# A change to a kernel

A Trainium2 kernel in raw Bass. Each change is traced through the code before it is run; then its result is given, and at the end why.

## The inputs

From the reference program:

~~~python
kernel_name = 'mk_decoder_postln_d1_seqx_r4_e4b050'
~~~

The reference program's inputs, by name, type and shape:

~~~text
x: float32 [16, 128, 256]
ctx_1024: float32 [16, 128, 256]
L0_attn_Wq: float32 [256, 1024]
L0_attn_Wkv: float32 [256, 2048]
L0_attn_Wo: float32 [1024, 256]
L0_attn_bo: float32 [256]
L0_xattn_igate_kernel: float32 [768, 4]
L0_xattn_igate_bias: float32 [4]
L0_xattn_fgate_kernel: float32 [768, 4]
L0_xattn_fgate_bias: float32 [4]
L0_xattn_rms_scale: float32 [64]
L0_ffn_gamma: float32 [256]
L0_ffn_beta: float32 [256]
L0_ffn_Wr: float32 [256, 8]
L0_ffn_br: float32 [8]
L0_ffn_W1: float32 [8, 256, 1024]
L0_ffn_b1: float32 [8, 1024]
L0_ffn_W2: float32 [8, 1024, 256]
L0_ffn_b2: float32 [8, 256]
~~~

## The kernel

This version passes the check below. Parts that the changes do not touch are left out, as marked.

~~~python
from contextlib import ExitStack
import concourse.bass as bass
from concourse import mybir
F32 = mybir.dt.float32
F32R = mybir.dt.float32r
I32 = mybir.dt.int32
U32 = mybir.dt.uint32
ALU = mybir.AluOpType
ACT = mybir.ActivationFunctionType
AX = mybir.AxisListType
P = 128
LN_EPS = 1e-5
MLSTM_EPS = 1e-6
RMS_EPS = 1e-6
class Chain:
    def __init__(self, eng, sem):
        self.eng, self.sem, self.base, self.k = eng, sem, 0, 0
    def start(self, base):
        self.base, self.k = base, 0
    def link(self, ins):
        self.k += 1
        ins.then_inc(self.sem, 1)
        self.eng.wait_ge(self.sem, self.base + self.k)
def decoder_layer(nc, x, ctx, wq, wkv, wo, bo, ig_w, ig_b, fg_w, fg_b, rms, gamma, beta,
                  wr, br, w1, b1, w2, b2, out):
    B, S, D = x.shape
    INNER = wq.shape[1]
    HD = 64
    NH = INNER // HD
    KC = D // P
    PAIRS = B // 2
    STEPS = 4
    IC = INNER // P
    SCALE = float(HD) ** -0.5
    XH = ig_w.shape[1]
    E, _, F = w1.shape
    FC = F // P
    QUADS = B // 4
    N_TILES = (2 * B * S + E + E * (P - 1)) // P
    MAX_E_TILES = B * S // P + 1
    REGION = MAX_E_TILES * P
    N_ROWS = (E + 1) * REGION
    assert S == P and D == 2 * P and NH == 16 and XH == 4 and XH * HD == D and N_TILES % 2 == 0
    es = ExitStack()
    with es:
        def sb(name, shape, dt=F32):
            return es.enter_context(nc.sbuf_tensor(name, shape, dt))
        def sem(name):
            return es.enter_context(nc.semaphore(name))
# ... lines 50 to 52 left out
        def over(area, base, name, words):
            return nc.alloc_sbuf_tensor_at(name, [P, words], F32R, offset=base + area)
        W_WORDS = KC * F + FC * D
        arena_at = nc.sbuf_base
        arena = sb("arena", [P, 4 * W_WORDS])
        RING = 3
        DEPTH = 4
# ... lines 60 to 74 left out
        w_raw = sb("w_raw", [P, W_WORDS])
# ... lines 76 to 88 left out
        def carve(area, n):
            v = area[:, off[0]:off[0] + n]
            off[0] += n
            return v
# ... lines 93 to 114 left out
        AUG = P + 2
# ... lines 116 to 120 left out
        BH = B * XH
# ... lines 122 to 146 left out
        off[0] = 0
        yz, b2_sb, dterm = [carve(w_raw, D)[0:E, :] for _ in range(3)]
        ctx_aug = sb("ctx_aug", [P, 2, 2, KC, AUG])
        GR = 36
# ... lines 151 to 199 left out
        gmax_dram = nc.dram_tensor("gmax_dram", [PAIRS, XH, 2 * S], F32, kind="Internal").ap()
        xg_dram = nc.dram_tensor("xg_dram", [N_ROWS, D], F32, kind="Internal").ap()
        y_dram = nc.dram_tensor("y_dram", [N_TILES * P, D], F32, kind="Internal").ap()
# ... lines 203 to 209 left out
        banks = es.enter_context(nc.psum_tensor("bank", [P, 8 * 512], F32))
        bank = [banks[:, 512 * i:512 * (i + 1)] for i in range(8)]
        ps_ring = [*bank[0:6], bank[7]]
        ps_score = banks[:, 2 * 512:4 * 512]
        ps_pT = banks[:, 4 * 512:6 * 512]
        ps_oT = bank[6]
        ps_wo = bank[7]
        wgt_banks = (bank[0], bank[1], bank[2], bank[7])
        ident_ready = sem("ident_ready")
        x_loaded = sem("x_loaded")
# ... lines 220 to 244 left out
        dve_step = sem("dve_step")
# ... lines 246 to 306 left out
        b2_loaded = sem("b2_loaded")
        c_ready = sem("c_ready")
        csum_done = sem("csum_done")
        dterm_ready = sem("dterm_ready")
        wgtT_done = sem("wgtT_done")
        wgtT_copied = sem("wgtT_copied")
# ... lines 313 to 322 left out
        ZERO_ROWS = N_ROWS // P // (E + 1)
        LOOPED = N_TILES - 12
        BY_DVE = 3
        assert LOOPED % DEPTH == 0
        def fillers(i, s):
            def of(kind, p, *a):
                return [(kind, p, *a)] if 0 <= p < PAIRS else []
# ... lines 330 to 341 left out
        A, Y, Z = PAIRS - 3, PAIRS - 2, PAIRS - 1
        DRAIN = [("w", Z, 1, 0), ("C", Z), ("w", Z, 1, 1), ("T", Y), ("X", Z), ("U", Y, 0), ("G", Z), ("U", Y, 1), ("N", A),
                 ("L", A), ("B", Z), ("S", Z), ("T", Z), ("R", A), ("U", Z, 0), ("U", Z, 1), ("N", Y), ("L", Y), ("N", Z),
                 ("L", Z), ("R", Y), ("R", Z)]
        def u_of(p):
            return u2[p == Z]
        def step(s):
            return s // 2, s % 2
        FIRST = [("x", 0), ("q", 0, 0), ("k", 0, 0), ("q", 0, 1), ("k", 0, 1), ("v", 0, 0, 0)]
# ... lines 351 to 365 left out
        def ring(un):
            return [ps_ring[k] for k, _ in place[un]]
        def done(eng, un):
            eng.wait_ge(proj_done, ordinal[un] + 1)
        def read(eng, un):
            for k, n in place[un]:
                eng.wait_ge(ring_free[k], n + 1)
        block = es.enter_context(nc.Block())
        @block.sync
        def _(sp):
# ... lines 376 to 401 left out
            def clear_rows(k):
                sp.dma_start(xg_dram.rearrange("(p r) d -> p r d", p=P)[:, k * ZERO_ROWS:(k + 1) * ZERO_ROWS, :],
                             zeros[:, :].unsqueeze(1).broadcast_to([P, ZERO_ROWS, D])).then_inc(zeros_stored, 16)
            def clear_out(k):
                n = N_TILES // 2
                sp.dma_start(y_dram.rearrange("(p r) d -> p r d", p=P)[:, k * n:(k + 1) * n, :],
                             zeros[:, :].unsqueeze(1).broadcast_to([P, n, D])).then_inc(out_cleared, 16)
            def spread_maxima(p):
                sp.wait_ge(gmax_ready, p + 1)
                sp.dma_start(gmax_dram[p], gmax).then_inc(gmax_stored, 16)
                sp.wait_ge(gmax_stored, 16 * (p + 1))
                if p > 0:
                    done(sp, ("U", p - 1, 1))
                for b in range(2):
                    sp.dma_start(dec[:, b, :, :],
                                 gmax_dram[p:p + 1, :, b * S:(b + 1) * S].broadcast_to([P, XH, S]))\
                        .then_inc(mrep_loaded[b], 16)
# ... lines 419 to 438 left out
            def row_of(j):
                at = sp.value_load(tile_row[0:1, bass.ds(j, 1)], min_val=0, max_val=N_ROWS - P)
                return bass.ds(at, P)
# ... lines 442 to 447 left out
            def slots(j, z, more):
                if more:
                    rows = row_of(j + DEPTH)
                    sp.wait_ge(xgT_done, j + 1)
                    sp.dma_start(xg[z], xg_dram[rows, :]).then_inc(xg_loaded[z], 16)
                sp.wait_ge(y_copied, j + 1)
                sp.dma_start(y_dram[bass.ds(j * P, P), :], ysb[z]).then_inc(y_stored[z], 16)
# ... lines 455 to 457 left out
            for j in range(LOOPED, N_TILES):
                slots(j, j % DEPTH, j + DEPTH < N_TILES)
            for q in range(QUADS):
                sp.wait_ge(out_ready, q + 1)
                sp.wait_ge(out_scaled, q + 1)
                sp.dma_start(out[4 * q:4 * q + 4].rearrange("b s d -> s b d"), xres[:, 4 * q:4 * q + 4, :])\
                    .then_inc(stored, 16)
            sp.wait_ge(stored, 16 * QUADS)
        @block.gpsimd
        def _(pool):
# ... lines 468 to 478 left out
            pool.wait_ge(wo_rounded, 1)
            pool.tensor_tensor(wo_lo[:, :, :], wo_raw, wo_hi.bitcast(F32), ALU.subtract).then_inc(wo_split, 1)
            pool.wait_ge(wo_split, 1)
            for to, n, step_, base in ((em8, E, 1, -E), (first_row, E, REGION, 1), (iotile, N_TILES, 1, 0),
# ... lines 483 to 491 left out
            def load_raw(e, part):
                if part == 0:
                    pool.dma_start(w_raw[:, 0:KC * F].rearrange("p (c f) -> p c f", c=KC),
                                   w1[e].rearrange("(c p) f -> p c f", p=P)).then_inc(w_loaded[0], 16)
                else:
                    pool.dma_start(w_raw[:, KC * F:].rearrange("p (c n) -> p c n", c=FC),
                                   w2[e].rearrange("(c p) n -> p c n", p=P)).then_inc(w_loaded[1], 16)
            def load_bias(e):
                if e > 0:
                    pool.wait_ge(b1_loaded, 16 * e)
                pool.dma_start(b1_rep[:, e % RING, :], b1[e:e + 1, :].broadcast_to([P, F])).then_inc(b1_loaded, 16)
            def load_after_first(part):
                pool.wait_ge(w_split, part + 1)
                load_raw(1, part)
            def rest_of_second(part):
                n = (512, D)[part]
                both = w_ring[:, 1, part * W_WORDS:(part + 1) * W_WORDS].rearrange("p (g k n) -> p g k n", k=2, n=n)
                pool.wait_ge(w_rounded, part + 3)
                pool.tensor_tensor(both[:, :, 1, :], w_raw[:, part * KC * F:(part + 1) * KC * F]
                                   .rearrange("p (g n) -> p g n", n=n), both[:, :, 0, :].bitcast(F32), ALU.subtract)\
                    .then_inc(w_split, 1)
                pool.wait_ge(w_split, part + 3)
                load_raw(2, part)
            def split(e, part):
# ... lines 516 to 521 left out
                pool.wait_ge(w_rounded, 2 * e + part + 1)
                pool.tensor_tensor(both[:, :, 1, :], raw, both[:, :, 0, :].bitcast(F32), ALU.subtract)\
                    .then_inc(w_split, 1)
                if e + 1 < E:
                    pool.wait_ge(w_split, 2 * e + part + 1)
                    load_raw(e + 1, part)
            def rstd_of_pair(p):
                pool.wait_ge(var_ready, p + 1)
                pool.tensor_tensor(rstd[:, :], ve[:, :], neghalf[:, 0:2], ALU.pow).then_inc(rstd_ready, 1)
            def mask(p, b):
                pool.wait_ge(decay_done, 2 * p + b + 1)
                pool.affine_select(out=dec[:, b, :, :], in_=dec[:, b, :, :], compare_op=ALU.is_ge, fill=0.0, base=0,
                                   pattern=[[0, XH], [1, S]], channel_multiplier=-1).then_inc(masked, 1)
            def head_norm(p):
                pool.wait_ge(sumsq_ready, p + 1)
                pool.tensor_tensor(rsq[:, :], ssq[:, :], neghalf[:, 0:8], ALU.pow).then_inc(rsq_ready, 1)
            def both_norms(p):
                pool.wait_ge(var2_ready, p + 1)
                pool.tensor_tensor(rstd2[:, :], var2[:, :], neghalf[:, 0:4], ALU.pow).then_inc(rstd2_ready, 1)
            def scale_xn(p):
                xn2 = xn_all[:, 2 * p:2 * p + 2, :]
                pool.wait_ge(xn_normed, p + 1)
                pool.tensor_tensor(xn2, xn2, gamma_rep.unsqueeze(1).broadcast_to([P, 2, D]), ALU.mult)\
                    .then_inc(xn_scaled, 1)
                pool.wait_ge(xn_scaled, p + 1)
                pool.tensor_tensor(xn2, xn2, beta_rep.unsqueeze(1).broadcast_to([P, 2, D]), ALU.add)\
                    .then_inc(xn_ready, 1)
            def rstd_of(n):
                pool.wait_ge(var4_ready, n + 1)
                pool.tensor_tensor(rstd4[n % 2][:, :], ve4[n % 2][:, :], neghalf[:, 0:4], ALU.pow).then_inc(rstd4_ready, 1)
            def scatter(p):
                if p == 0:
                    pool.wait_ge(zeros_stored, 16 * (E + 1))
                pool.wait_ge(slot_ready, p + 1)
                for b in range(2 * p, 2 * p + 2):
                    for k in range(2):
                        pool.indirect_dma_start(xg_dram, bass.IndirectOffsetOnAxis(ap=slot[:, k, b:b + 1], axis=0),
                                                xn_all[:, b, :], None).then_inc(scattered, 16)
# ... lines 560 to 567 left out
                    if s == 0 and i >= 2:
                        mask(i - 2, 1)
                    if s == 0 and i >= 1:
                        rstd_of_pair(i - 1)
                    if (i, s) == (Z, 2):
                        done(pool, ("v", Z, 1, 1))
                        for part in range(2):
                            load_raw(0, part)
                    if s == 2 and i >= 2:
                        head_norm(i - 2)
                    if s == 3 and i >= 3:
                        scatter(i - 3)
                    if s == 3 and i >= 2:
                        both_norms(i - 2)
            for b in range(2):
                mask(Y, b)
            rstd_of_pair(Z)
            scale_xn(A)
            load_bias(0)
            load_bias(1)
            load_after_first(0)
            head_norm(Y)
            load_after_first(1)
            for b in range(2):
                mask(Z, b)
            scatter(A)
            both_norms(Y)
            head_norm(Z)
            scale_xn(Y)
            both_norms(Z)
            load_bias(2)
            scatter(Y)
            scatter(Z)
            pool.wait_ge(y_rows_ready, 1)
            for part in range(2):
                rest_of_second(part)
            for part in range(2):
                split(2, part)
            pool.wait_ge(route_ready, 1)
            stores = []
            for e in range(RING, E):
                if e == E - 1:
                    stores = [pool.value_load(stored_by[0:1, at:at + 1], min_val=16, max_val=16 * (N_TILES // DEPTH + 1))
                              for at in range(4 * DEPTH)]
                pool.wait_ge(y_done, pool.value_load(tile_end[0:1, e - RING:e - RING + 1], min_val=1, max_val=N_TILES))
                pool.sem_inc(pool_seen, 1)
                load_bias(e)
                for part in range(2):
                    split(e, part)
                if e == E - 3:
                    pool.tensor_tensor(xres[:, :, :], xres[:, :, :], xres[:, :, :], ALU.add).then_inc(input_doubled, 1)
            pool.wait_ge(w_split, 2 * E)
            pool.dma_start(b2_sb, b2).then_inc(b2_loaded, 16)
            def rows_stored(h, k):
                for z in range(DEPTH):
                    pool.wait_ge(y_stored[z], stores[(2 * h + k) * DEPTH + z])
                    pool.sem_inc(pool_seen, 1)
            def gather(k, b, landed):
                pool.indirect_dma_start(y_all[:, k, b, :], None, y_dram,
                                        bass.IndirectOffsetOnAxis(ap=y_row[:, k, b:b + 1], axis=0)).then_inc(landed, 16)
            def add_low(b):
                low = y_all[:, 0, b, :]
                pool.wait_ge(low_gathered[b % 4], 16 * (b // 4 + 1))
                pool.tensor_tensor(low, low, share[:, 0, b:b + 1].broadcast_to([P, D]), ALU.mult).then_inc(low_weighed, 1)
                pool.wait_ge(low_weighed, b - b // 4 + 1)
                pool.tensor_tensor(low, low, xres[:, b, :], ALU.add).then_inc(low_added, 1)
            pool.wait_ge(input_doubled, 1)
            for b in range(B):
                if b % 8 == 0:
                    rows_stored(b // 8, 0)
                gather(0, b, low_gathered[b % 4])
                if b >= 2 and (b - 2) % 4 != BY_DVE:
                    add_low(b - 2)
            add_low(B - 2)
            for b in range(B):
                if b % 8 == 0:
                    rows_stored(b // 8, 1)
                if b == 0:
                    pool.indirect_dma_start(yz, None, y_dram, bass.IndirectOffsetOnAxis(ap=zslot[:, 0:1], axis=0))\
                        .then_inc(z_gathered, 16)
                gather(1, b, gathered[b // 2])
            for q in range(QUADS):
                rstd_of(q)
            for z in range(DEPTH):
                pool.wait_ge(y_stored[z], 16 * (N_TILES // DEPTH + 1))
        @block.tensor
        def _(pe):
            def three(out, l_hi, l_lo, r_hi, r_lo, start, stop):
                pe.matmul(out, l_hi, r_hi, start=start, stop=False)
                pe.matmul(out, l_hi, r_lo, start=False, stop=False)
                return pe.matmul(out, l_lo, r_hi, start=False, stop=stop)
            def unit(un):
                kind, p, *a = un
                dst = ring(un)[0]
                if kind == "x":
                    pe.wait_ge(xs_loaded, 16 * (p + 1))
                    for c in range(KC):
                        for b in range(2):
                            last = pe.transpose(dst[:, (2 * c + b) * P:(2 * c + b + 1) * P], xs[:, b, c * P:(c + 1) * P],
                                                ident[:, :])
                elif kind in "qk":
                    g, = a
                    if g == 0:
                        read(pe, ("x", p))
                    if p == 0 and g % 2 == 0:
                        pe.wait_ge(attn_split, 3 * (g // 2) + "qk".index(kind) + 1)
                    hi, lo = (wq_hi, wq_lo) if kind == "q" else (wkv_hi, wkv_lo)
                    for j in range(2):
                        n = slice((2 * g + j) * P, (2 * g + j + 1) * P)
                        for c in range(KC):
                            last = three(dst[:, j * 2 * S:(j + 1) * 2 * S], hi[:, c, n], lo[:, c, n],
                                         xT_hi[p % 2][:, c, :], xT_lo[p % 2][:, c, :], c == 0, c == KC - 1)
                elif kind == "v":
                    b, half = a
                    if p == 0:
                        pe.wait_ge(attn_split, 3 * half + 3)
                    t, n = slice(b * S, (b + 1) * S), slice(INNER + half * 512, INNER + (half + 1) * 512)
                    for c in range(KC):
                        last = three(dst[:, :], xT_hi[p % 2][:, c, t], xT_lo[p % 2][:, c, t], wkv_hi[:, c, n], wkv_lo[:, c, n],
                                     c == 0, c == KC - 1)
                elif kind in "XC":
                    if kind == "X":
                        pe.wait_ge(x1_ready, p + 1)
                    else:
                        pe.wait_ge(ctx_loaded[p % 2], 32 * (p // 2 + 1))
                    for c in range(KC):
                        for b in range(2):
                            src = xres[:, 2 * p + b, c * P:(c + 1) * P] if kind == "X" else \
                                ctx_aug[:, p % 2, b, c, 1:P + 1]
                            last = pe.transpose(dst[:, (2 * c + b) * P:(2 * c + b + 1) * P], src, ident[:, :])
                elif kind == "G":
                    pe.wait_ge(gws_ready, 1)
                    if p < Z:
                        pe.wait_ge(wo_read, 2 * (p + 1))
                    read(pe, ("X", p))
                    read(pe, ("C", p))
                    for c in range(KC):
                        pe.matmul(dst[0:GR, 0:2 * S], gw[:, c, :], x1T[p % 2][:, c, :], start=c == 0, stop=False)
                    for c in range(KC):
                        last = pe.matmul(dst[0:GR, 0:2 * S], gws[:, c, :], ctxT[p % 2][:, c, :], start=False,
                                         stop=c == KC - 1)
                elif kind == "S":
                    pe.wait_ge(em_ready, p + 1)
                    for k, rows in enumerate((gdiff, cum)):
                        for b in range(2):
                            at = (2 * k + b) * XH
                            last = pe.transpose(dst[:, at:at + XH], rows[:, b * S:(b + 1) * S], ident[0:XH, 0:XH])
                elif kind == "T":
                    if p < Y:
                        pe.wait_ge(pT_copied, STEPS * (p + 2) + 1)
                    for c in range(KC):
                        for b in range(2):
                            for odd in range(2):
                                r = HD * odd
                                last = pe.matmul(ring(un)[odd][:, (2 * b + c) * S:(2 * b + c + 1) * S],
                                                 ctxT[p % 2][r:r + HD, c, b * S:(b + 1) * S],
                                                 x1T[p % 2][r:r + HD, c, b * S:(b + 1) * S], start=True, stop=True)
                elif kind == "B":
                    pe.wait_ge(gmax_ready, p + 1)
                    for h in range(XH):
                        at = h % 2 * 2 * S
                        last = pe.matmul(ring(un)[h // 2][:, at:at + 2 * S], ident[0:XH, h:h + 1].broadcast_to([XH, P]),
# ... lines 730 to 794 left out
            def run(part):
                for un in part:
                    if un[0] == "w":
                        out_proj(*un[1:])
                    else:
                        for k, n in place[un]:
                            if n > 0:
                                pe.wait_ge(ring_free[k], n)
                        unit(un)
            def weights_transposed(n):
                pe.wait_ge(probs_ready, n + 1)
                if n > 0:
                    pe.wait_ge(pT_copied, n)
                if n % STEPS == 1 and n // STEPS >= 2:
                    read(pe, ("T", n // STEPS - 2))
                for h in range(8):
                    last = pe.transpose(ps_pT[:, h * S:(h + 1) * S], probs[:, n % 2, h * S:(h + 1) * S], ident[:, :])
                last.then_inc(pT_done, 1)
# ... lines 813 to 825 left out
            def fill(n):
                for _ in range(n):
                    pe.matmul(bank[6][:, 0:P], ident[:, :], ident[:, :], start=True, stop=True)
            pe.wait_ge(ident_ready, 3)
            fill(4)
# ... lines 831 to 850 left out
            def slot_transposes(j, z):
                pe.wait_ge(xg_loaded[z], 4 * (j - z) + 16)
                for c in range(KC):
                    last = pe.transpose(bank[0][:, c * P:(c + 1) * P], xg[z][:, c * P:(c + 1) * P], ident[:, :])
                last.then_inc(xgT_done, 1)
            def hidden(j, par, half, e):
# ... lines 857 to 863 left out
                for c in range(KC):
                    f = 2 * (c * F + half * 512)
                    hi, lo = w_ring[:, z, f:f + 512], w_ring[:, z, f + 512:f + 1024]
                    pe.matmul(bank[1 + half][:, :], xgT_hi[:, par, c, :], hi, start=c == 0, stop=False)
                    pe.matmul(bank[1 + half][:, :], xgT_hi[:, par, c, :], lo, start=False, stop=False)
                    last = pe.matmul(bank[1 + half][:, :], xgT_lo[:, par, c, :], hi, start=False, stop=c == KC - 1)
                last.then_inc(hid_done, 1)
            def hidden_transposes(j, par):
                for half in range(2):
                    pe.wait_ge(hid_biased, 2 * j + half + 1)
                    for c in range(4):
                        f = (4 * half + c) * P
                        last = pe.transpose(bank[3 + half][:, c * P:(c + 1) * P], hid[par][:, f:f + P], ident[:, :])
                    last.then_inc(hidT_done, 1)
            def expert_of(j):
                return pe.value_load(tile_e[0:1, bass.ds(j, 1)], min_val=0, max_val=E - 1)
            def expert_out(j, par, e, look):
                z = e % RING
                y = bank[5 + par]
                found = None
                pe.wait_ge(w_split, 2 * e + 2)
# ... lines 885 to 896 left out
            def tile(j, z, ahead, e, e_next, look):
                par = z % 2
                if ahead >= 1:
                    hidden(j + 1, 1 - par, 0, e_next)
                hidden_transposes(j, par)
                if ahead >= 1:
                    hidden(j + 1, 1 - par, 1, e_next)
                if ahead >= 2:
                    pe.wait_ge(xgT_split, j + 2)
                    slot_transposes(j + 2, (z + 2) % DEPTH)
                return expert_out(j, par, e, look)
# ... lines 908 to 913 left out
            BODY = 8
# ... lines 915 to 921 left out
            for j in range(N_TILES - BODY, N_TILES):
                found = tile(j, j % DEPTH, min(2, N_TILES - 1 - j), e, e_next, j < N_TILES - 2)
                e, e_next = e_next, found
            for g in range(QUADS):
                for b in range(4):
                    last = pe.transpose(wgt_banks[g][0:E, b * S:(b + 1) * S], wgt[:, 4 * g + b, :], ident[:, :])
                last.then_inc(wgtT_done, 1)
            def part(b):
                at = (3, 4, 5, 6, 0, 1, 2, 7)[b % 8] * 512 + b // 8 * D
                return banks[:, at:at + D]
            pe.wait_ge(y_copied, N_TILES)
            pe.wait_ge(wgtT_copied, QUADS)
            pe.wait_ge(c_ready, 1)
            pe.matmul(bank[2][0:E, 0:D], ones[0:E, 0:E], dterm, start=True, stop=True).then_inc(csum_done, 1)
            pe.wait_ge(dterm_ready, 1)
            for b in range(B):
                if b >= 8:
                    pe.wait_ge(part_read, b - 7)
                pe.matmul(part(b), wgtT[:, b * S:(b + 1) * S], yz, start=True, stop=True).then_inc(part_done, 1)
        @block.scalar
        def _(act):
# ... lines 943 to 972 left out
            def copies(part):
                for un in part:
                    copy_unit(un)
            def exponentials(n, odd):
                if odd == 0:
                    act.wait_ge(max_ready, n + 1)
                for h in range(4 * odd, 4 * odd + 4):
                    last = nc.scalar.activation(probs[:, n % 2, h * S:(h + 1) * S], ps_score[:, h * S:(h + 1) * S],
                                                ACT.Exp, bias=negmx[:, n % 2, h:h + 1],
                                                accum_out=rsum[:, n % 2, h:h + 1])
                if odd == 1:
                    last.then_inc(exp_done, 1)
            def soft_gates(p):
                act.wait_ge(gates_read, p + 1)
                nc.scalar.activation(softp, gmax, ACT.Abs, bias=fb[:, 0:1]).then_inc(abs_done, 1)
                act.wait_ge(abs_done, p + 1)
                nc.scalar.activation(softp, softp, ACT.Exp, scale=-1.0).then_inc(expf_done, 1)
                act.wait_ge(expf_done, p + 1)
                nc.scalar.activation(softp, softp, ACT.Ln, bias=1.0).then_inc(lnf_done, 1)
            def exp_of_m(p):
                act.wait_ge(m_ready, p + 1)
                nc.scalar.activation(cum, cum, ACT.Exp, scale=-1.0).then_inc(em_ready, 1)
            def choice_exp(p):
                act.wait_ge(route_exp_in, p + 1)
                nc.scalar.activation(ex, logit, ACT.Exp).then_inc(route_exp_out, 1)
# ... lines 998 to 1010 left out
            def round_early(e, part):
                n = (512, D)[part]
                both = w_ring[:, e, part * W_WORDS:(part + 1) * W_WORDS].rearrange("p (g k n) -> p g k n", k=2, n=n)
                act.wait_ge(w_loaded[part], 16 * e + 16)
                nc.scalar.copy(both[:, :, 0, :], w_raw[:, part * KC * F:(part + 1) * KC * F]
                               .rearrange("p (g n) -> p g n", n=n)).then_inc(w_rounded, 1)
# ... lines 1017 to 1083 left out
            def round_xg(j, par):
                act.wait_ge(xgT_done, j + 1)
                nc.scalar.copy(xgT_hi[:, par, :, :], bank[0][:, 0:KC * P].rearrange("p (c t) -> p c t", c=KC))\
                    .then_inc(xgT_rounded, 1)
            def relu(j, par):
                for half in range(2):
                    act.wait_ge(hidT_done, 2 * j + half + 1)
                    nc.scalar.activation(hidT_hi[:, par, 4 * half:4 * half + 4, :],
                                         bank[3 + half][:, :].rearrange("p (c t) -> p c t", c=4), ACT.Relu)\
                        .then_inc(hidT_rounded, 1)
            act.wait_ge(scattered, 16 * 2 * B)
# ... lines 1095 to 1100 left out
            for j in range(LOOPED, N_TILES):
                relu(j, j % 2)
                if j + 2 < N_TILES:
                    round_xg(j + 2, j % 2)
            for g in range(QUADS):
                act.wait_ge(wgtT_done, g + 1)
                nc.scalar.copy(wgtT[:, 4 * g * S:4 * (g + 1) * S], wgt_banks[g][0:E, :]).then_inc(wgtT_copied, 1)
            for q in range(QUADS):
                act.wait_ge(shift_ready, q + 1)
                for b in range(1 if q < QUADS - 1 else 2, 4):
                    last = nc.scalar.activation(xres[:, 4 * q + b, :], y_all[:, 0, 4 * q + b, :], ACT.Identity,
                                                bias=shift4[q % 2][:, b:b + 1], scale=rstd4[q % 2][:, b:b + 1])
                last.then_inc(out_scaled, 1)
        @block.vector
        def _(dve):
            chain = Chain(dve, dve_step)
            chain.start(0)
            def maxima(n):
                dve.wait_ge(scores_done, n + 1)
                nc.vector.tensor_reduce(negmx[:, n % 2, :], ps_score.rearrange("p (h t) -> p h t", h=8), AX.X, ALU.max,
                                        negate=True).then_inc(max_ready, 1)
            def weights_of(n):
                dve.wait_ge(exp_done, n + 1)
                chain.link(nc.vector.reciprocal(rinv[:, n % 2, :], rsum[:, n % 2, :]))
                p = probs[:, n % 2, :].rearrange("p (h t) -> p h t", h=8)
                nc.vector.tensor_tensor(p, p, rinv[:, n % 2, :].unsqueeze(2).broadcast_to([P, 8, S]), ALU.mult)\
                    .then_inc(probs_ready, 1)
            def rest_x(p):
                dve.wait_ge(x_rounded, p + 1)
                un = ("x", p)
                dve.tensor_tensor(xT_lo[p % 2][:, :, :], ring(un)[0].rearrange("p (c t) -> p c t", c=KC),
                                  xT_hi[p % 2][:, :, :].bitcast(F32), ALU.subtract).then_inc(ring_free[place[un][0][0]], 1)
            def rest_o(n):
                half, b = step(n % STEPS)
                dve.wait_ge(oT_rounded, n + 1)
                hi, lo = (t[:, b, 4 * half:4 * half + 4, :] for t in (oT_hi, oT_lo))
                dve.tensor_tensor(lo, ps_oT.rearrange("p (c t) -> p c t", c=4), hi.bitcast(F32), ALU.subtract)\
                    .then_inc(oT_split, 1)
            def read_wo(i, b):
                dve.wait_ge(wo_done, 2 * i + b + 1)
                nc.vector.tensor_tensor(yln[:, b, :], ps_wo[:, 0:D], bo_rep[:, :], ALU.add).then_inc(wo_read, 1)
            def moments(i):
                dve.wait_ge(wo_read, 2 * i + 2)
                for b in range(2):
                    last = nc.vector.tensor_tensor(yln[:, b, :], yln[:, b, :], xres[:, 2 * i + b, :], ALU.add)
                chain.link(last)
                for b in range(2):
                    last = nc.vector.bn_stats(stats[:, b, :], yln[:, b, :])
                chain.link(last)
                for b in range(2):
                    last = nc.vector.bn_aggr(mv[:, b, :], stats[:, b, :])
                chain.link(last)
                nc.vector.tensor_scalar(ve[:, :], mv[:, :, 1], LN_EPS, None, ALU.add).then_inc(var_ready, 1)
            def normalise(i):
                dve.wait_ge(rstd_ready, i + 1)
                for b in range(2):
                    last = nc.vector.tensor_scalar(xres[:, 2 * i + b, :], yln[:, b, :], mv[:, b, 0:1],
                                                   rstd[:, b:b + 1], ALU.subtract, ALU.mult)
                last.then_inc(x1_ready, 1)
            def read_gates(p):
                un = ("G", p)
                done(dve, un)
                if p > 0:
                    dve.wait_ge(gmax_stored, 16 * p)
                dve.tensor_scalar(gdiff, ring(un)[0][0:XH, 0:2 * S], ib[:, 0:1], None, ALU.add)
                dve.tensor_copy(gmax, ring(un)[0][32:32 + XH, 0:2 * S]).then_inc(gates_read, 1)
                dve.wait_ge(gates_read, p + 1)
                dve.sem_inc(ring_free[place[un][0][0]], 1)
            def gate_sums(p):
                dve.wait_ge(lnf_done, p + 1)
                chain.link(dve.tensor_scalar(gmax, gmax, fb[:, 0:1], 0.0, ALU.add, ALU.min))
                for b in range(2):
                    t = slice(b * S, (b + 1) * S)
                    last = dve.tensor_tensor_scan(cum[:, t], gmax[:, t], softp[:, t], 0.0, ALU.add, ALU.subtract)
                chain.link(last)
                chain.link(dve.tensor_tensor(gdiff, gdiff, cum, ALU.subtract))
                for b in range(2):
                    t = slice(b * S, (b + 1) * S)
# ... lines 1179 to 1182 left out
            def weigh(p):
                un = ("T", p)
                done(dve, un)
                dve.wait_ge(masked, 2 * p + 2)
                for odd in range(2):
                    to = dec[:, :, :, :].rearrange("p b (c z) t -> p b c z t", z=2)[:, :, :, odd, :]
                    dve.scalar_tensor_tensor(to, ring(un)[odd][:, :].rearrange("p (b c t) -> p b c t", b=2, c=2),
                                             float(HD) ** -0.5, to, ALU.mult, ALU.mult)\
                        .then_inc(ring_free[place[un][odd][0]], 1)
# ... lines 1192 to 1226 left out
            def both_norms(p):
                dve.wait_ge(rstd2_ready, p + 1)
                chain.link(dve.tensor_tensor(rboth[:, :], rstd2[:, 0:2], rstd2[:, 2:4], ALU.mult))
                for b in range(2):
                    last = dve.tensor_scalar(xn_all[:, 2 * p + b, :], xres[:, 2 * p + b, :], mv2[:, b, 0:1],
                                             rboth[:, b:b + 1], ALU.subtract, ALU.mult)
                if p < Z:
                    last.then_inc(xn_normed, 1)
# ... lines 1235 to 1240 left out
                for b in range(2):
                    last = dve.tensor_scalar(xres[:, 2 * p + b, :], xres[:, 2 * p + b, :], mv2[:, b, 0:1],
                                             rstd2[:, b:b + 1], ALU.subtract, ALU.mult)
                chain.link(last)
            def over_e(v):
                return v.unsqueeze(2).broadcast_to([P, 2, E])
            def over_b(v):
                return v.unsqueeze(1).broadcast_to([P, 2, E])
            def logits_in(p):
                un = ("L", p)
                done(dve, un)
                dve.tensor_tensor(logit, ring(un)[0][:, 0:2 * E].rearrange("p (b e) -> p b e", e=E), over_b(br_rep[:, :]),
                                  ALU.add).then_inc(ring_free[place[un][0][0]], 1)
                read(dve, un)
                chain.link(dve.tensor_reduce(top, logit, AX.X, ALU.max))
                dve.tensor_tensor(logit, logit, over_e(top), ALU.subtract).then_inc(route_exp_in, 1)
            def first_choice(p):
                dve.wait_ge(route_exp_out, p + 1)
                dve.tensor_reduce(tot, ex, AX.X, ALU.add).then_inc(tot_ready, 1)
                pick(p, 0)
                dve.wait_ge(tot_ready, p + 1)
                chain.link(dve.scalar_tensor_tensor(ex, hot[:, 0, :, :], -2.0, ex, ALU.mult, ALU.add))
            def pick(p, k):
                pair = slice(2 * p, 2 * p + 2)
                chain.link(dve.tensor_reduce(best[:, k, :], ex, AX.X, ALU.max))
                chain.link(dve.tensor_tensor(is_top, ex, over_e(best[:, k, :]), ALU.is_equal))
                chain.link(dve.tensor_tensor(is_top, is_top, over_b(em8[:, :]), ALU.mult))
                chain.link(dve.tensor_reduce(idx[:, k, pair], is_top, AX.X, ALU.min))
                chain.link(dve.tensor_tensor(hot[:, k, :, :], over_b(em8[:, :]), over_e(idx[:, k, pair]), ALU.is_equal))
# ... lines 1270 to 1282 left out
            def choose(p):
                first_choice(p)
                second_choice(p)
            def find_slots(p):
                un = ("R", p)
                done(dve, un)
                if p == PAIRS - 1:
                    chain.link(dve.tensor_scalar(n1, ring(un)[0][:, 2 * E:3 * E + 4], 1.0, None, ALU.add))
                dve.tensor_tensor(rank, ring(un)[0][:, 0:2 * E].rearrange("p (b e) -> p b e", e=E),
                                  over_b(first_row[:, :]), ALU.add).then_inc(ring_free[place[un][0][0]], 1)
                read(dve, un)
                chain.link(dve.tensor_tensor(of_hot, hot, rank.unsqueeze(1).broadcast_to([P, 2, 2, E]), ALU.mult))
                pair = slice(2 * p, 2 * p + 2)
                chain.link(dve.tensor_reduce(row_f[:, :, pair], of_hot, AX.X, ALU.add))
                dve.tensor_copy(slot[:, :, pair], row_f[:, :, pair]).then_inc(slot_ready, 1)
            def rest_early(e, part):
                n = (512, D)[part]
                both = w_ring[:, e, part * W_WORDS:(part + 1) * W_WORDS].rearrange("p (g k n) -> p g k n", k=2, n=n)
                dve.wait_ge(w_rounded, 2 * e + part + 1)
                dve.tensor_tensor(both[:, :, 1, :], w_raw[:, part * KC * F:(part + 1) * KC * F]
                                  .rearrange("p (g n) -> p g n", n=n), both[:, :, 0, :].bitcast(F32), ALU.subtract)\
                    .then_inc(w_split, 1)
            attn_w = ((wq_hi, wq_lo[:, :, :], wq_raw), (wkv_hi[:, :, 0:INNER], wkv_lo[:, :, 0:INNER], wk_raw),
                      (wkv_hi[:, :, INNER:], wkv_lo[:, :, INNER:], wv_raw))
            rest_x(0)
            for part in range(2):
                n = slice(part * 512, (part + 1) * 512)
                for k, (hi, lo, raw) in enumerate(attn_w):
                    dve.wait_ge(attn_rounded, 3 * part + k + 1)
                    dve.tensor_tensor(lo[:, :, n], raw[:, :, n], hi[:, :, n].bitcast(F32), ALU.subtract)\
                        .then_inc(attn_split, 1)
                if part == 0:
                    maxima(0)
            weights_of(0)
            def second_attention_starts():
                dve.wait_ge(x_loaded, 16)
                dve.wait_ge(small_loaded, 16 * 7)
                dve.tensor_tensor(gws[:, :, :], gw[:, KC:2 * KC, :], gw[:, 2 * KC:3 * KC, :], ALU.add)\
                    .then_inc(gws_ready, 1)
                dve.tensor_scalar(rms_rep[:, :], rms_rep[:, :], 1.0, None, ALU.add).then_inc(rms_ready, 1)
                dve.wait_ge(rms_ready, 1)
                dve.wait_ge(consts_ready, 5)
                dve.wait_ge(gamma_loaded, 32)
# ... lines 1326 to 1408 left out
            chain.link(dve.tensor_tensor(first_f, first_f, iorow[:, :], ALU.add))
            chain.link(dve.tensor_tensor(y_first[:, :], ends, tiles_e, ALU.subtract))
            dve.tensor_copy(tile_row[:, :], first_f).then_inc(route_ready, 1)
            def rows_of_y():
# ... lines 1413 to 1415 left out
                chain.link(dve.tensor_copy(zslot[:, :], zslot_f[:, :]))
                chain.link(dve.tensor_tensor(shift[:, :], y_first[:, :], first_row[:, :], ALU.subtract))
                chain.link(dve.tensor_scalar(shift[:, :], shift[:, :], 1.0, None, ALU.add))
                which = idx[:, :, :].rearrange("p k b -> p (k b)")
# ... lines 1420 to 1432 left out
                chain.link(dve.tensor_tensor(share[:, 0, :], part_of[:, 0, :], part_of[:, 1, :], ALU.add))
                chain.link(dve.tensor_tensor(part_of[:, :, :], score[:, :, :], part_of[:, :, :], ALU.subtract))
                chain.link(dve.tensor_tensor(share[:, 1, :], part_of[:, 0, :], part_of[:, 1, :], ALU.add))
                chain.link(dve.tensor_scalar(upto, n1[:, E:E + 4], -1.0, 1.0 / P, ALU.add, ALU.mult))
# ... lines 1437 to 1444 left out
                                             wide[:, 0:4 * N_TILES].rearrange("p (k j z) -> p k z j", j=N_TILES // DEPTH, z=DEPTH),
                                             AX.X, ALU.add))
                dve.tensor_scalar(stored_by[:, :], count, 16.0, 16.0, ALU.mult, ALU.add).then_inc(y_rows_ready, 1)
            dve.wait_ge(out_cleared, 32)
            rows_of_y()
            def bias(j, par, e, half):
                dve.wait_ge(hid_done, 2 * j + half + 1)
                dve.tensor_tensor(hid[par][:, half * 512:(half + 1) * 512], bank[1 + half][:, :],
                                  b1_rep[:, e % RING, half * 512:(half + 1) * 512], ALU.add).then_inc(hid_biased, 1)
            def rows_out(j, z):
                dve.wait_ge(y_done, j + 1)
                dve.wait_ge(y_stored[z], 4 * (j - z) + 16)
                dve.tensor_reduce(ysb[z], bank[5 + z % 2][:, :].rearrange("p (k n) -> p n k", k=2), AX.X, ALU.add)\
                    .then_inc(y_copied, 1)
            def expert_of(j):
                return dve.value_load(tile_e[0:1, bass.ds(j, 1)], min_val=0, max_val=E - 1)
            dve.wait_ge(route_ready, 1)
            dve.wait_ge(scattered, 16 * 2 * B)
            for z in range(DEPTH):
                dve.sem_inc(y_stored[z], 16)
            def rest_xg(j, par):
                dve.wait_ge(xgT_rounded, j + 1)
                dve.tensor_tensor(xgT_lo[:, par, :, :], bank[0][:, 0:KC * P].rearrange("p (c t) -> p c t", c=KC),
                                  xgT_hi[:, par, :, :].bitcast(F32), ALU.subtract).then_inc(xgT_split, 1)
            def rest_hidden(j, par):
                for half in range(2):
                    dve.wait_ge(hidT_rounded, 2 * j + half + 1)
                    hi = hidT_hi[:, par, 4 * half:4 * half + 4, :].rearrange("p c t -> p (c t)")
                    lo = hidT_lo[:, par, 4 * half:4 * half + 4, :].rearrange("p c t -> p (c t)")
                    dve.scalar_tensor_tensor(lo, bank[3 + half][:, :], 0.0, hi.bitcast(F32), ALU.max, ALU.subtract)\
                        .then_inc(hidT_split, 1)
            def tile(j, z, ahead):
                par = z % 2
                if ahead >= 1:
                    e = expert_of(j + 1)
                    bias(j + 1, 1 - par, e, 0)
                rest_hidden(j, par)
                if ahead >= 1:
                    bias(j + 1, 1 - par, e, 1)
                if ahead >= 2:
                    rest_xg(j + 2, par)
                rows_out(j, z)
            rest_xg(0, 0)
            e0 = expert_of(0)
            for half in range(2):
                bias(0, 0, e0, half)
            rest_xg(1, 1)
            with dve.Fori(0, LOOPED // DEPTH) as t:
                for z in range(DEPTH):
                    tile(DEPTH * t + z, z, 2)
            for j in range(LOOPED, N_TILES):
                tile(j, j % DEPTH, min(2, N_TILES - 1 - j))
            def constants_in(b):
                at = (3, 4, 5, 6, 0, 1, 2, 7)[b % 8] * 512 + b // 8 * D
                dve.wait_ge(part_done, b + 1)
                dve.tensor_tensor(y_all[:, 0, b, :], y_all[:, 0, b, :], banks[:, at:at + D], ALU.add).then_inc(part_read, 1)
            def normalise_out(q):
                dve.wait_ge(rstd4_ready, q + 1)
                k = q % 2
                dve.scalar_tensor_tensor(shift4[k][:, :], mv4[k][:, :, 0], -1.0, rstd4[k][:, :], ALU.mult, ALU.mult)\
                    .then_inc(shift_ready, 1)
                for b in range(1 if q < QUADS - 1 else 2):
                    last = dve.tensor_scalar(xres[:, 4 * q + b, :], y_all[:, 0, 4 * q + b, :], mv4[k][:, b, 0:1],
                                             rstd4[k][:, b:b + 1], ALU.subtract, ALU.mult)
                last.then_inc(out_ready, 1)
            def add_high(b):
                z = y_all[:, 0, b, :]
                dve.wait_ge(gathered[b // 2], 16 * 2)
                if b % 4 != BY_DVE:
                    dve.wait_ge(low_added, b - b // 4 + 1)
                dve.scalar_tensor_tensor(z, y_all[:, 1, b, :], share[:, 1, b:b + 1], z, ALU.mult, ALU.add)\
                    .then_inc(high_added, 1)
            dve.wait_ge(z_gathered, 16)
            dve.wait_ge(b2_loaded, 16)
            dve.tensor_tensor(dterm, yz, b2_sb, ALU.add).then_inc(c_ready, 1)
            dve.wait_ge(input_doubled, 1)
            for b in range(BY_DVE, B, 4):
                dve.wait_ge(low_gathered[BY_DVE], 16 * (b // 4 + 1))
                last = dve.scalar_tensor_tensor(y_all[:, 0, b, :], y_all[:, 0, b, :], share[:, 0, b:b + 1], xres[:, b, :],
                                                ALU.mult, ALU.add)
            chain.link(last)
            for b in range(4):
                add_high(b)
            dve.wait_ge(csum_done, 1)
            chain.link(dve.tensor_tensor(b2_sb, b2_sb, dterm, ALU.subtract))
            dve.tensor_tensor(yz, b2_sb, bank[2][0:E, 0:D], ALU.add).then_inc(dterm_ready, 1)
            for q in range(QUADS):
                for b in range(4 * q, 4 * q + 4):
                    dve.wait_ge(high_added, b + 1)
                    constants_in(b)
                    if b + 4 < B:
                        add_high(b + 4)
                    dve.wait_ge(part_read, b + 1)
                    last = dve.bn_stats(stats4[:, b % 4, :], y_all[:, 0, b, :])
                chain.link(last)
                for b in range(4):
                    last = dve.bn_aggr(mv4[q % 2][:, b, :], stats4[:, b, :])
                chain.link(last)
                if q > 1:
                    dve.wait_ge(out_scaled, q - 1)
                dve.tensor_scalar(ve4[q % 2][:, :], mv4[q % 2][:, :, 1], LN_EPS, None, ALU.add).then_inc(var4_ready, 1)
                if q:
                    normalise_out(q - 1)
            normalise_out(QUADS - 1)
_INS = ['x', 'ctx_1024', 'L0_attn_Wq', 'L0_attn_Wkv', 'L0_attn_Wo', 'L0_attn_bo', 'L0_xattn_igate_kernel',
        'L0_xattn_igate_bias', 'L0_xattn_fgate_kernel', 'L0_xattn_fgate_bias', 'L0_xattn_rms_scale',
        'L0_ffn_gamma', 'L0_ffn_beta', 'L0_ffn_Wr', 'L0_ffn_br', 'L0_ffn_W1', 'L0_ffn_b1', 'L0_ffn_W2', 'L0_ffn_b2']
_OUTS = [((16, 128, 256), 'float32')]
def kernel(**inputs):
    import numpy as _np
    import concourse.bacc as _bacc
    from concourse import mybir as _mybir
    from concourse.bass_utils import run_bass_kernel_spmd as _run
    nc = _bacc.Bacc("TRN2", target_bir_lowering=False, num_devices=1)
    arrays, args = {}, []
    for name in _INS:
        a = _np.ascontiguousarray(inputs[name])
        arrays[f"in_{name}_dram"] = a
        args.append(nc.dram_tensor(f"in_{name}_dram", a.shape, _mybir.dt.from_np(a.dtype), kind="ExternalInput").ap())
    for i, (shape, dtype) in enumerate(_OUTS):
        dt = _mybir.dt.from_np(_np.dtype(dtype))
        args.append(nc.dram_tensor(f"out_{i}_dram", shape, dt, kind="ExternalOutput").ap())
    decoder_layer(nc, *args)
    r = _run(nc, [arrays], core_ids=[0])
    got = tuple(r.results[0][f"out_{i}_dram"] for i in range(len(_OUTS)))
    return got[0]
~~~

## The check

Each version is built for the chip and then run in the instruction-level simulator with its race detector on. The run must end, and the outputs must be finite and agree with the reference within bounds. A version can fail by a data race, a semaphore race, a deadlock, NaN or inf, wrong values, a read of memory that it has not written, or a refusal by the build. The simulator fills memory that was never written with NaN and refuses most reads of bytes that still belong to an earlier tile.

## Change 1, to the kernel above

~~~diff
--- before.py
+++ after.py
@@ -645,8 +645,10 @@
                 if b == 0:
                     pool.indirect_dma_start(yz, None, y_dram, bass.IndirectOffsetOnAxis(ap=zslot[:, 0:1], axis=0))\
                         .then_inc(z_gathered, 16)
+                if b == 13:
+                    rstd_of(0)
                 gather(1, b, gathered[b // 2])
-            for q in range(QUADS):
+            for q in range(1, QUADS):
                 rstd_of(q)
             for z in range(DEPTH):
                 pool.wait_ge(y_stored[z], 16 * (N_TILES // DEPTH + 1))
@@ -1522,12 +1524,13 @@
                 dve.wait_ge(low_gathered[BY_DVE], 16 * (b // 4 + 1))
                 last = dve.scalar_tensor_tensor(y_all[:, 0, b, :], y_all[:, 0, b, :], share[:, 0, b:b + 1], xres[:, b, :],
                                                 ALU.mult, ALU.add)
-            chain.link(last)
-            for b in range(4):
+            dve.wait_ge(c_ready, 1)
+            chain.link(dve.tensor_tensor(b2_sb, b2_sb, dterm, ALU.subtract))
+            add_high(0)
+            dve.wait_ge(csum_done, 1)
+            dve.tensor_tensor(yz, b2_sb, bank[2][0:E, 0:D], ALU.add).then_inc(dterm_ready, 1)
+            for b in range(1, 4):
                 add_high(b)
-            dve.wait_ge(csum_done, 1)
-            chain.link(dve.tensor_tensor(b2_sb, b2_sb, dterm, ALU.subtract))
-            dve.tensor_tensor(yz, b2_sb, bank[2][0:E, 0:D], ALU.add).then_inc(dterm_ready, 1)
             for q in range(QUADS):
                 for b in range(4 * q, 4 * q + 4):
                     dve.wait_ge(high_added, b + 1)
~~~

### Trace

1. The hunks.
 - Pool, second gather loop: `if b == 13: rstd_of(0)` is put before `gather(1, 13, gathered[6])`. It touches `var4_ready`, `ve4[0]`, `neghalf`, `rstd4[0]`, `rstd4_ready`.
 - Pool, after the loop: `range(1, QUADS)` in place of `range(QUADS)`.
 - Vector: `chain.link(last)` on the low-half loop is removed, and `dve.wait_ge(c_ready, 1)` is added. The `b2_sb - dterm` subtraction moves before `add_high(0)`. `csum_done` wait and the `yz` write come after `add_high(0)`, then `add_high(1..3)`. It touches `b2_sb`, `dterm`, `yz`, bank 2, `dve_step`, `dterm_ready`, `high_added`.

2. Count of `rstd_of`. B is 16, QUADS is 4. Pool runs n = 0 at b = 13, then 1, 2, 3. The waits are `var4_ready` ≥ 1, 2, 3, 4 and `rstd4_ready` reaches 1..4 in the same order. `normalise_out(q)` waits q + 1, so each value still means the same write.

3. Can Pool stall for ever at b = 13, holding back gathers 13, 14, 15 that Vector needs? `var4_ready` reaches 1 at the end of Vector's q = 0. Before that Vector runs `add_high(0..3)`, and with `if b + 4 < B`, `add_high(4..7)`. The largest wait is `gathered[3]` ≥ 32, met by gathers 6 and 7, already issued. `add_high(8)` belongs to q = 1, after the increment. `low_added` waits up to 6 for b = 7 - 1 = 6: 6 - 1 + 1 = 6; all `add_low` calls precede the second loop.

4. The rest of that path: `constants_in(0..3)` needs `part_done` 1..4. PE issues those after `dterm_ready`, and `if b >= 8` keeps `part_read` out of the first eight. `dterm_ready` needs `csum_done`, which needs `y_copied`, `wgtT_copied` and `c_ready`. `c_ready` needs `z_gathered` and `b2_loaded`, both issued by Pool before b = 13. The `q > 1` wait on `out_scaled` does not apply to q = 0. No cycle closes.

5. Does the new order on Vector deadlock? `add_high(0)` waits `gathered[0]` ≥ 32 and `low_added` ≥ 1, from Pool, which at that point waits on nothing from `dterm_ready`. Pool reaches b = 13 after gathers 0 and 1. Then `csum_done` depends on `c_ready` from this engine, already incremented. It closes.

6. Read-after-write on `dterm`: formerly the `csum_done` wait implied it. Now `dve.wait_ge(c_ready, 1)` stands directly before the subtraction, and `c_ready` is incremented by the `dterm` write itself. The same instruction read `b2_sb`, so its in-place overwrite is also ordered. PE's csum matmul reads `ones` and `dterm`; the subtraction only reads `dterm` too.

7. The removed link: are writes of `y_all[:, 0, 3, :]` (and 7, 11, 15) complete before `add_high(3)` reads them? The skill's VectorE page warns that DRAIN does not protect a same-engine read after write; a semaphore is needed. The subtraction comes after the four low-half instructions, and `chain.link` waits for its completion. The Trainium skill on TensorE and PSUM states that VectorE's queue is strict FIFO. Its VectorE page says the next op does not start until the pipe empties, but that an op that is not held may start earlier, so this alone is thin. The skill also names one intervening DVE op as removing the stale read; here there are the subtraction, its semaphore wait, `add_high(0)`, the `yz` write, and `add_high(1)` and `(2)`. The old link on b = 15 covered b = 3 by the same later-completion relation. `add_high(0)` itself reads element 0, written by Pool and guarded by `low_added`. The suspicion closes on `chain.link(dve.tensor_tensor(b2_sb, b2_sb, dterm, ALU.subtract))`.

8. Chain numbering: `link` raises `self.k` and waits `base + k` at build time. One link fewer lowers both increments and later thresholds by one. No printed line on another engine waits on `dve_step`.

9. The `yz` write: it reads `b2_sb` (complete by the link) and bank 2 after `csum_done`. The earlier read of `yz` finished by `c_ready`. PE reads `yz` only after `dterm_ready`, and its next write to bank 2, `part(6)`, also follows it. ACT's copy out of bank 2 is behind `wgtT_copied` ≥ 4 before the csum matmul. No bank collision arises.

10. `ve4[0]` reuse at q = 2: Vector waits `out_scaled` ≥ 1, behind `shift_ready` 1, behind `rstd4_ready` 1, after Pool's read. `rstd4[0]` is overwritten by `rstd_of(2)` after `var4_ready` 3, also behind `out_scaled` 1; Vector's own q = 0 reads precede it through `out_ready`'s instructions and later links.

11. `gathered[6]` gets 16 from gather 12 and 16 from gather 13; the only wait is for 32, so the split across `rstd_of(0)` is harmless. Operands are unchanged: Pool touches SBUF only.

12. Values: the same expressions are computed, with `high_added` still in order 0, 1, 2, 3. The riskiest new access is `add_high(3)` reading the low half without its own link, closed by the link on the later subtraction. The forecast is a pass.

Verdict before the run: it passes the check (chance of passing: 93 in 100).

### Result

The version passed the check. It also gave the right result on a Trainium2 chip.

## Why change 1 passed

A near version failed with a data race:

~~~text
RaceCondition: Single-core race (core 0)
READ(w_raw) without proper synchronization with prior op WRITE(w_raw) which is DVE instruction #1010, but this READ is only synchronized with DVE instructions through #1008.
Prior Instruction I-10752 : DVE TensorTensor wait:S[b2_loaded]>=16 out=[dt.float32@w_raw_set+512:[[4096, 8], [1, 256]]] in=[dt.float32@w_raw_set:[[4096, 8], [1, 256]], dt.float32@w_raw_set+256:[[4096, 8], [1, 256]]] op=AluOpType.add  update:S[c_ready]++1
[cut]
~~~

From that version to this one:

~~~diff
--- before.py
+++ after.py
@@ -1525,4 +1525,5 @@
                 last = dve.scalar_tensor_tensor(y_all[:, 0, b, :], y_all[:, 0, b, :], share[:, 0, b:b + 1], xres[:, b, :],
                                                 ALU.mult, ALU.add)
+            dve.wait_ge(c_ready, 1)
             chain.link(dve.tensor_tensor(b2_sb, b2_sb, dterm, ALU.subtract))
             add_high(0)
~~~

The place most likely to break is the early `dterm` read. In the kernel before the change, `dve.wait_ge(csum_done, 1)` stood before `b2_sb - dterm`. PE increments `csum_done` only after its own `c_ready` wait, and `chain.link(last)` on the same queue also followed the `dterm` write. The change removes that link and moves the subtraction ahead of the `csum_done` wait. `dve.wait_ge(c_ready, 1)` takes their place, and the `dterm` write itself increments `c_ready`.

The near version lacks only that line. Its message names the prior write: the add from `w_raw_set` and `w_raw_set+256` into `w_raw_set+512`, which is `dterm`, with `update:S[c_ready]++1`. The reader is synchronized only through #1008, short of #1010. The pair's second instruction is cut; it is likely the subtraction.

The deciding rule: a read on Vector needs a wait or an explicit drain covering the earlier Vector write. The VectorE page agrees that DRAIN makes no same-engine read after write safe. It also says one intervening DVE op removed the stale read, and four low-half ops stand between here, so harm on a chip from the near version is doubtful and not run.

The low halves of b = 3, 7, 11, 15 stay covered by the link on the later subtraction. Of the `gather(1, b, ...)` calls, the early `rstd_of(0)` needs only 0 to 7, issued before b = 13.

The trace in hindsight. The forecast was right. Step 6 decided it: `c_ready` is incremented by the `dterm` write and waited on directly before the subtraction. Recounted: `low_added` for b = 6 is 6 - 1 + 1 = 6, `part(6)` lies in bank 2, and `gathered[6]` takes gathers 12 and 13. Step 12 ranked `add_high(3)` as the riskiest access, while the near run shows the `dterm` read was the one a missing line exposes; both were closed. The simulator pass settles for the checker the doubt whether the later link covers b = 3, and the chip run gave the right result. No step leaned on a left-out line for its finding.

To carry over. When a same-engine read is moved ahead of a cross-engine wait that indirectly covered its producer, and a completion link between them is dropped, check that a wait covering the producer (here on its own semaphore) or an explicit drain now stands before the read.
